# Graph transformer layers with neighbour-list attention, feed-forward and a dense fallback

A Trainium2 kernel in Tile, and a series of changes to it. Each change is traced through the code, then its result is given.

The fast path `by_edges` reads the adjacency rows into short neighbour lists, orders tokens by list length, and attends over gathered key and value rows. `first` projects keys and values tile by tile while the lists are built. `first_queries` then projects queries to `q_d[0]` and already steps the generator `attend`, which `advance` resumes according to a credit. Per layer, `feed_forward` runs on TensorE block by block, while VectorE and Pool work on attention for later blocks and the sync queue loads the next weights. Tiles of one tag share a fixed number of slots, recorded reads and writes order the engines, and flags decide at the end whether the dense path `by_rows` must redo the work.

## The inputs

The reference program's inputs, by name, type and shape:

~~~text
x: float32 [2708, 512]
adj: int32 [2708, 2708]
L0_gnn_Wq: float32 [512, 512]
L0_gnn_bq: float32 [512]
L0_gnn_Wk: float32 [512, 512]
L0_gnn_bk: float32 [512]
L0_gnn_Wv: float32 [512, 512]
L0_gnn_bv: float32 [512]
L0_gnn_Wo: float32 [512, 512]
L0_gnn_bo: float32 [512]
L0_gnn_W1: float32 [2048, 512]
L0_gnn_b1: float32 [2048]
L0_gnn_W2: float32 [512, 2048]
L0_gnn_b2: float32 [512]
L0_gnn_ln1_g: float32 [512]
L0_gnn_ln1_b: float32 [512]
L0_gnn_ln2_g: float32 [512]
L0_gnn_ln2_b: float32 [512]
L1_gnn_Wq: float32 [512, 512]
L1_gnn_bq: float32 [512]
L1_gnn_Wk: float32 [512, 512]
L1_gnn_bk: float32 [512]
L1_gnn_Wv: float32 [512, 512]
L1_gnn_bv: float32 [512]
L1_gnn_Wo: float32 [512, 512]
L1_gnn_bo: float32 [512]
L1_gnn_W1: float32 [2048, 512]
L1_gnn_b1: float32 [2048]
L1_gnn_W2: float32 [512, 2048]
L1_gnn_b2: float32 [512]
L1_gnn_ln1_g: float32 [512]
L1_gnn_ln1_b: float32 [512]
L1_gnn_ln2_g: float32 [512]
L1_gnn_ln2_b: float32 [512]
~~~

## The kernel

This version passes the check below. Parts that the changes do not touch are left out, as marked.

~~~python
from contextlib import ExitStack
import concourse.bass as bass
import concourse.tile as tile
from concourse import mybir
from concourse.masks import make_identity
from concourse._compat import with_exitstack
F32 = mybir.dt.float32
I32 = mybir.dt.int32
U16 = mybir.dt.uint16
BF16 = mybir.dt.bfloat16
AF = mybir.ActivationFunctionType
ALU = mybir.AluOpType
AX = mybir.AxisListType
PSUM = bass.MemoryType.PSUM
DRAM = bass.MemoryType.DRAM
P = 128
DM = 512
NH = 8
DK = DM // NH
FF = 2048
NC = DM // P
NP = NH // 2
NFC = FF // P
TB = 512
KB = 512
EPS = 1e-5
NEG = -1.0e9
LOWEST = -3.0e38
SAFE = 60.0
LIST = 24
SEG = 247
CAPS = (22, 14, 13, 12, 12, 11, 11, 10, 10, 9, 9, 9, 9, 8, 8, 8, 7, 7, 7, 6, 5, 3)
SLOTS = 2
QB = 3
KVB = 5
CXB = 3
AHEAD = 8
XB, XBS = 256, 11
LEAD = 1.3
QT = 6
OWN = 11
EARLY = 3
PACE = (0.62, 0.72)
@with_exitstack
def by_rows(ctx: ExitStack, tc: tile.TileContext, x, xT, adj, layers, out):
    nc = tc.nc
    N = x.shape[0]
    NT = (N + P - 1) // P
    NKB = (N + KB - 1) // KB
    blocks = [(b, min(TB, N - b)) for b in range(0, N, TB)]
    const = ctx.enter_context(tc.tile_pool(name="const", bufs=1))
    big = ctx.enter_context(tc.tile_pool(name="big", bufs=1))
    dram = ctx.enter_context(tc.tile_pool(name="dram", bufs=1, space=DRAM))
    ident = const.tile([P, P], F32, name="ident")
    make_identity(nc, ident)
    mhalf = const.tile([P, 1], F32, name="mhalf")
    nc.gpsimd.memset(mhalf, -0.5)
    qT_d = dram.tile([DM, N], F32, name="qT_d")
    cT_d = dram.tile([DM, N], F32, name="cT_d")
    x1_d = dram.tile([N, DM], F32, name="x1_d")
    x1T_d = dram.tile([DM, N], F32, name="x1T_d")
    def chunked(ap):
        return ap.rearrange("(c p) n -> p c n", p=P)
    def spread(pool, vec, name):
        t = pool.tile([P, DM], F32, name=name)
        nc.sync.dma_start(out=t, in_=vec.to_broadcast([P, DM]))
        return t
    def project(w, srcT):
        kT = big.tile([P, NP, N], F32, tag="kT", name="kT")
        v = big.tile([P, NT, DM], F32, tag="v", name="v")
        with tc.tile_pool(name="pw", bufs=1) as pw, tc.tile_pool(
            name="px", bufs=3
        ) as px, tc.tile_pool(name="pp", bufs=4, space=PSUM) as pp:
            xs = {}
            def load(i):
                b, bw = blocks[i]
                xs[i] = px.tile([P, NC, TB], F32, tag="xg", name="xg")
                nc.sync.dma_start(out=xs[i][:, :, :bw], in_=chunked(srcT)[:, :, b : b + bw])
            load(0)
            wt = {}
            for n in ("Wk", "Wq", "Wv"):
                wt[n] = pw.tile([P, NC, DM], F32, tag=n, name=n)
                nc.sync.dma_start(out=wt[n], in_=chunked(w[n]))
            bk = pw.tile([P, NC], F32, name="bk")
            nc.sync.dma_start(out=bk, in_=w["bk"])
            bq = pw.tile([P, NC], F32, name="bq")
            nc.sync.dma_start(out=bq, in_=w["bq"])
            bv = spread(pw, w["bv"], "bv")
            for i, (b, bw) in enumerate(blocks):
# ... lines 90 to 92 left out
                for m in range(NC):
                    ps = pp.tile([P, TB], F32, tag="ps", name="ps")
# ... lines 95 to 105 left out
                qs = px.tile([P, NC, TB], F32, tag="qs", name="qs", bufs=2)
                for m in range(NC):
                    ps = pp.tile([P, TB], F32, tag="ps", name="ps")
# ... lines 109 to 120 left out
                for t0 in range(0, bw, P):
                    r = min(P, bw - t0)
                    ps = pp.tile([P, TB], F32, tag="ps", name="ps")
# ... lines 124 to 133 left out
    def attend(kT, v):
        with tc.tile_pool(name="aq", bufs=2) as aq, tc.tile_pool(
            name="am", bufs=2
        ) as am, tc.tile_pool(name="asc", bufs=4) as asc, tc.tile_pool(
            name="apt", bufs=6
        ) as apt, tc.tile_pool(name="asm", bufs=4) as asm, tc.tile_pool(
            name="ps_s", bufs=2, space=PSUM
        ) as ps_s, tc.tile_pool(name="ps_t", bufs=2, space=PSUM) as ps_t, tc.tile_pool(
            name="ps_c", bufs=2, space=PSUM
        ) as ps_c:
            ready = {}
            def prepare(t):
                q0, r = t * P, min(P, N - t * P)
                qt = aq.tile([P, NP, P], F32, tag="qt", name="qt")
                nc.sync.dma_start(out=qt[:, :, :r], in_=chunked(qT_d)[:, :, q0 : q0 + r])
                aj = am.tile([P, N], I32, tag="aj", name="aj", bufs=1)
                nc.sync.dma_start(out=aj[:r], in_=adj[q0 : q0 + r, :])
                mk = am.tile([P, N], F32, tag="mk", name="mk")
                nc.vector.tensor_scalar(mk[:r], aj[:r], 0.0, NEG, ALU.is_equal, ALU.mult)
                dg = asm.tile([P, P], F32, tag="dg", name="dg", bufs=1)
# ... lines 154 to 158 left out
            def scores(t, j):
                r = min(P, N - t * P)
                qt, mk = ready[t]
                s = [asc.tile([P, NT * P], F32, tag="s", name="s") for _ in range(2)]
                for a in range(2):
                    nc.gpsimd.memset(s[a][:, N:], 0.0)
                mx = asm.tile([P, 2, NKB], F32, tag="mx", name="mx")
                for c in range(NKB):
                    k0, kw = c * KB, min(KB, N - c * KB)
                    ps = ps_s.tile([P, 2, KB], F32, tag="ps", name="ps")
# ... lines 169 to 188 left out
                nm = asm.tile([P, 2], F32, tag="nm", name="nm")
                nc.vector.tensor_reduce(nm[:r], mx[:r], AX.X, ALU.max, negate=True)
                rs = asm.tile([P, 2], F32, tag="rs", name="rs")
# ... lines 192 to 199 left out
                ri = asm.tile([P, 2], F32, tag="ri", name="ri")
                nc.vector.reciprocal(ri[:r], rs[:r])
                rb = asm.tile([P, 2, DK], F32, tag="rb", name="rb")
                nc.vector.tensor_copy(rb[:r], ri[:r].unsqueeze(2).to_broadcast([r, 2, DK]))
                return s, rb
            def weigh(t, j, s, rb, ct):
                r = min(P, N - t * P)
                cp = ps_c.tile([P, P], F32, tag="cp", name="cp", bufs=1)
                rp = ps_c.tile([P, P], F32, tag="rp", name="rp", bufs=1)
                def flip(g):
                    pts = []
                    n = min(4, NT - g)
                    for a in range(2):
                        tp = ps_t.tile([P, 4, P], F32, tag="tp", name="tp")
                        for i in range(n):
                            nc.tensor.transpose(
                                tp[:, i, :r],
                                s[a][:r, (g + i) * P : (g + i + 1) * P],
                                ident[:r, :r],
                            )
                        pt = apt.tile([P, 4, P], F32, tag="pt", name="pt")
                        if a == 0:
                            nc.vector.tensor_copy(pt[:, :n, :r], tp[:, :n, :r])
                        else:
                            nc.scalar.copy(pt[:, :n, :r], tp[:, :n, :r])
                        pts.append(pt)
                    return g, n, pts
# ... lines 227 to 253 left out
                rt = asm.tile([P, P], F32, tag="rt", name="rt", bufs=2)
                nc.scalar.copy(rt[:, :r], rp[:, :r])
                nc.vector.tensor_tensor(ct[:, j, :r], cp[:, :r], rt[:, :r], ALU.mult)
            def finish(t, j, s, rb, ct):
                weigh(t, j, s, rb, ct)
                if j == NP - 1:
                    q0, r = t * P, min(P, N - t * P)
                    nc.gpsimd.dma_start(out=chunked(cT_d)[:, :, q0 : q0 + r], in_=ct[:, :, :r])
            prepare(0)
            pending = None
            for t in range(NT):
                ct = aq.tile([P, NP, P], F32, tag="ct", name="ct")
# ... lines 266 to 273 left out
    def feed_forward(w, src, dst, dstT):
        w1 = big.tile([P, NC, FF], F32, tag="kT", name="w1")
        w2 = big.tile([P, NFC, DM], F32, tag="v", name="w2")
        with tc.tile_pool(name="fw", bufs=1) as fw, tc.tile_pool(
            name="fx", bufs=2
        ) as fx, tc.tile_pool(name="fh", bufs=NFC) as fh, tc.tile_pool(
            name="fs", bufs=4
        ) as fs, tc.tile_pool(name="ps_o", bufs=2, space=PSUM) as ps_o, tc.tile_pool(
            name="ps_t", bufs=2, space=PSUM
        ) as ps_t, tc.tile_pool(name="ps_f", bufs=3, space=PSUM) as ps_f:
            wo = fw.tile([P, NC, DM], F32, name="wo")
# ... lines 285 to 288 left out
            b1 = fw.tile([P, NFC], F32, name="b1")
            nc.sync.dma_start(out=b1, in_=w["b1"])
            inputs = {}
            def load(i):
                b, bw = blocks[i]
                cg = fx.tile([P, NC, TB], F32, tag="cg", name="cg")
                nc.sync.dma_start(out=cg[:, :, :bw], in_=chunked(cT_d)[:, :, b : b + bw])
                xs = []
                for t0 in range(0, bw, P):
                    r = min(P, bw - t0)
                    xt = fs.tile([P, DM], F32, tag="xt", name="xt", bufs=6)
                    nc.sync.dma_start(out=xt[:r], in_=src[b + t0 : b + t0 + r, :])
                    nc.gpsimd.tensor_tensor(xt[:r], xt[:r], bo[:r], ALU.add)
                    xs.append(xt)
                inputs[i] = (cg, xs)
# ... lines 304 to 313 left out
            def norm(z, r, gain, shift):
                st = fs.tile([P, 6], F32, tag="st", name="st")
                nc.vector.bn_stats(st[:r], z[:r])
                mv = fs.tile([P, 2], F32, tag="mv", name="mv")
                nc.vector.bn_aggr(mv[:r], st[:r])
                va = fs.tile([P, 1], F32, tag="va", name="va")
                nc.vector.tensor_scalar(va[:r], mv[:r, 1:2], EPS, None, ALU.add)
                rd = fs.tile([P, 1], F32, tag="rd", name="rd")
# ... lines 322 to 327 left out
            def flip(z, r, to, t0):
                tp = ps_t.tile([P, NC, P], F32, tag="tp", name="tp")
                for c in range(NC):
                    nc.tensor.transpose(tp[:, c, :r], z[:r, c * P : (c + 1) * P], ident[:r, :r])
                nc.scalar.copy(to[:, :, t0 : t0 + r], tp[:, :, :r])
            def after_attention(i):
# ... lines 334 to 336 left out
                for n, t0 in enumerate(range(0, bw, P)):
                    r = min(P, bw - t0)
                    ps = ps_o.tile([P, DM], F32, tag="po", name="po")
# ... lines 340 to 347 left out
                    h = fs.tile([P, DM], F32, tag="h", name="h", bufs=8)
# ... lines 349 to 352 left out
            def turn(i, hs):
                b, bw = blocks[i]
                hT = fx.tile([P, NC, TB], F32, tag="hT", name="hT")
# ... lines 356 to 360 left out
            def hidden(i, hT):
                b, bw = blocks[i]
                fts = []
                for f in range(NFC):
                    ps = ps_f.tile([P, TB], F32, tag="pf", name="pf")
# ... lines 366 to 373 left out
                    ft = fh.tile([P, TB], F32, tag="ft", name="ft")
# ... lines 375 to 377 left out
            def finish(i, hs, fts):
                b, bw = blocks[i]
                oT = None
                if dstT is not None:
                    oT = fx.tile([P, NC, TB], F32, tag="cg", name="oT")
                for n, t0 in enumerate(range(0, bw, P)):
                    r = min(P, bw - t0)
                    ps = ps_o.tile([P, DM], F32, tag="po", name="po")
                    for f in range(NFC):
                        nc.tensor.matmul(
                            ps[:r],
                            fts[f][:, t0 : t0 + r],
                            w2[:, f, :],
                            start=(f == 0),
                            stop=(f == NFC - 1),
                        )
                    z = fs.tile([P, DM], F32, tag="z", name="z", bufs=3)
                    nc.vector.tensor_tensor(z[:r], ps[:r], hs[n][:r], ALU.add)
                    norm(z, r, g2, e2)
                    nc.gpsimd.dma_start(out=dst[b + t0 : b + t0 + r, :], in_=z[:r])
                    if oT is not None:
                        flip(z, r, oT, t0)
                if oT is not None:
                    nc.gpsimd.dma_start(out=chunked(dstT)[:, :, b : b + bw], in_=oT[:, :, :bw])
# ... lines 402 to 420 left out
def by_edges(ctx: ExitStack, tc: tile.TileContext, x, xT, adj, layers, out, good):
    nc = tc.nc
    N = x.shape[0]
    NT = (N + P - 1) // P
    LW = N - (NT - 1) * P
    NL = len(layers)
# ... lines 427 to 433 left out
    const = ctx.enter_context(tc.tile_pool(name="const", bufs=1))
    dram = ctx.enter_context(tc.tile_pool(name="dram", bufs=1, space=DRAM))
    wts = ctx.enter_context(tc.tile_pool(name="wts", bufs=1))
    rows = ctx.enter_context(tc.tile_pool(name="rows", bufs=1))
    small = ctx.enter_context(tc.tile_pool(name="small", bufs=4))
    dn = ctx.enter_context(tc.tile_pool(name="dn", bufs=2))
    ps_a = ctx.enter_context(tc.tile_pool(name="ps_a", bufs=1, space=PSUM))
    ps_f = ctx.enter_context(tc.tile_pool(name="ps_f", bufs=2, space=PSUM))
    ps = ctx.enter_context(tc.tile_pool(name="ps", bufs=4, space=PSUM))
    own = {}
    at = None
    ident = const.tile([P, P], F32, name="ident")
    make_identity(nc, ident)
    ones = const.tile([P, P], F32, name="ones")
    nc.gpsimd.memset(ones, 1.0)
    mhalf = const.tile([P, 1], F32, name="mhalf")
    nc.gpsimd.memset(mhalf, -0.5)
    idx = const.tile([P, NT, LIST], I32, name="idx")
    minus = const.tile([P, NT, LIST], F32, name="minus")
    ident_i = const.tile([P, NT], I32, name="ident_i")
    flags = const.tile([P, 4 + NL], F32, name="flags")
    nc.vector.memset(flags, 1.0)
    kv_d = [dram.tile([N, 2 * DM], F32, name=f"kv_d{n}") for n in range(NL)]
    q_d = [dram.tile([N, DM], F32, name=f"q_d{n}") for n in range(NL)]
    q_own = dram.tile([N, DM], F32, name="q_own")
    zT_d = [None] + [dram.tile([NT, P, NC, P], F32, name=f"zT_d{n}") for n in range(1, NL)]
    xb_d = [None] + [dram.tile([N, DM], F32, name=f"xb_d{n}") for n in range(1, NL)]
    rec_d = dram.tile([N, 32], F32, name="rec_d")
    def chunked(ap):
        return ap.rearrange("(c p) n -> p c n", p=P)
    def matrix(w, name, tag):
        src = chunked(w[name])
        t = wts.tile([P, src.shape[1], src.shape[2]], F32, tag=tag, name=tag)
        k = max(1, src.shape[1] // 4)
        for c in range(0, src.shape[1], k):
            nc.sync.dma_start(out=t[:, c : c + k, :], in_=src[:, c : c + k, :])
        return t
    def row(w, name, tag=None):
        t = rows.tile([P, DM], F32, tag=tag or name, name=name)
        nc.sync.dma_start(out=t, in_=w[name].to_broadcast([P, DM]))
        return t
    def given_column(w, name):
        t = small.tile([P, NC], F32, tag=name, name=name, bufs=1)
        nc.sync.dma_start(out=t, in_=w[name])
        return t
    def turned_row(col, name, scale):
        t = rows.tile([P, DM], F32, tag=name, name=name)
        dg = dn.tile([P, NC, P], F32, tag="row", name="dg", bufs=3)
        for c in range(NC):
            nc.vector.tensor_scalar(
                dg[:, c, :], ident, col[:, c : c + 1], scale, ALU.mult, ALU.mult
            )
        yield t
        pr = ps.tile([P, DM], F32, tag="g", name="pr")
        for c in range(NC):
            nc.tensor.matmul(pr[:, c * P : (c + 1) * P], ones, dg[:, c, :], start=True, stop=True)
        nc.vector.tensor_copy(t, pr)
    def project(xs, r, wm, name):
        o = ps.tile([P, DM], F32, tag="g", name=name)
        for c in range(NC):
            nc.tensor.matmul(o[:r], xs(c), wm[:, c, :], start=(c == 0), stop=(c == NC - 1))
        return o
    def finish(steps):
        for _ in steps:
            pass
    def column(w, name):
        t = small.tile([P, NC], F32, tag=name, name=name, bufs=1)
        nc.sync.dma_start(out=t, in_=w[name].rearrange("o (c p) -> p (o c)", p=P))
        return t
    def size(g):
        return min(P, N - g * P)
    def lists_of(pa):
        codes = [pa.tile([P, N], F32, tag=f"code{i}", name="code", bufs=1) for i in range(2)]
        def halves(code, kind, i):
            return code.bitcast(kind).rearrange("p (n two) -> p n two", two=2)[:, :, i]
# ... lines 509 to 516 left out
        diag = pa.tile([P, P], I32, tag="diag", name="diag", bufs=1)
        nc.gpsimd.tensor_copy(diag, ident)
        parts = [(m, min(SEG, N - m)) for m in range(0, N, SEG)]
        eighth = pa.tile([P, NT, len(parts)], F32, tag="eighth", name="eighth", bufs=1)
        nc.gpsimd.memset(eighth[:, NT - 1, :], 0.0)
        top = pa.tile([P, NT, LIST], F32, tag="top", name="top", bufs=1)
        nc.gpsimd.memset(top[:, NT - 1, :], 0.0)
        rec = pa.tile([P, NT, 32], F32, tag="rec", name="rec", bufs=1)
# ... lines 525 to 532 left out
        by = pa.tile([P, LIST], F32, tag="by", name="by", bufs=1)
# ... lines 534 to 540 left out
        tri = pa.tile([P, P], F32, tag="tri", name="tri", bufs=1)
# ... lines 542 to 550 left out
        new = pa.tile([P, NT, 32], F32, tag="new", name="new", bufs=1)
# ... lines 552 to 557 left out
        full = []
        def kept():
            t, tops = full.pop(0)
            nc.gpsimd.tensor_copy(eighth[: size(t), t, :], tops[: size(t), :, 7])
        def lists(t):
            q0, r = t * P, size(t)
            aj = pa.tile([P, N], I32, tag="aj", name="aj")
# ... lines 565 to 572 left out
            tops = pa.tile([P, len(parts), 8], F32, tag="tops", name="tops", bufs=3)
# ... lines 574 to 577 left out
            for k in range(0, LIST, 8):
                nc.vector.max(out=top[:r, t, k : k + 8], in_=left[:r])
                if k + 8 < LIST:
                    cb = pa.tile([P, len(parts) * 8], F32, tag="cb", name="cb")
# ... lines 582 to 588 left out
        def counted():
            while full:
                kept()
            big = lambda name: pa.tile([P, NT, LIST], F32, tag=name, name=name, bufs=1)
# ... lines 593 to 595 left out
            count = pa.tile([P, NT], F32, tag="count", name="count", bufs=1)
# ... lines 597 to 613 left out
            a2 = pa.tile([P, 2, LIST], F32, tag="sum0", name="sum0", bufs=1)
# ... lines 615 to 621 left out
            a = pa.tile([P, LIST], F32, tag="sum1", name="sum1", bufs=1)
            nc.vector.tensor_tensor(a, a2[:, 0, :], a2[:, 1, :], ALU.add)
            run = pa.tile([P, LIST], F32, tag="run0", name="run0", bufs=1)
# ... lines 625 to 627 left out
            while step < LIST:
                nxt = pa.tile([P, LIST], F32, tag=f"run{k}", name=f"run{k}", bufs=1)
# ... lines 630 to 637 left out
            most = pa.tile([P, 1], F32, tag="most", name="most", bufs=1)
# ... lines 639 to 642 left out
        def ranked(hot, before, half):
            at = pa.tile([P, NT], F32, tag="at", name="at", bufs=1)
            for h in range(2):
                ts = slice(h * half, (h + 1) * half)
                pr = ps.tile([P, DM], F32, tag="g", name="pr")
# ... lines 648 to 669 left out
            ranks = pa.tile([P, NT], I32, tag="ranks", name="ranks", bufs=1)
# ... lines 671 to 690 left out
            for load in (back, rest):
                for move in moved:
                    tc.add_manual_dep(
# ... lines 694 to 701 left out
        def listed():
            nc.vector.tensor_scalar(idx, new[:, :, :LIST], 1.0, 1.0, ALU.max, ALU.subtract)
            nc.vector.tensor_scalar(minus, new[:, :, :LIST], 0.0, NEG, ALU.is_equal, ALU.mult)
        return lists, counted, ranked, listed
    def first(w, meanwhile):
        xg = []
        def load():
            i = len(xg)
            b = i % XBS * XB
            bw = min(XB, N - b)
            t = wts.tile([P, NC, XB], F32, tag=f"w1_{5 + i % 3}", name="xg")
            nc.sync.dma_start(out=t[:, :, :bw], in_=chunked(xT)[:, :, b : b + bw])
            xg.append(t)
        def tokens(t, again):
            i, c0 = t * P // XB, t * P % XB
            if c0 == 0 and len(xg) < 2 * XBS:
                load()
            xs = xg[i + again * XBS]
            return lambda c: xs[:, c, c0 : c0 + size(t)]
        cols = given_column(w, "bq"), given_column(w, "bk")
        load()
        wk = matrix(w, "Wk", "wk")
        turning = turned_row(cols[1], "bk", 1.0)
        bk = next(turning)
        finish(turning)
        wv = matrix(w, "Wv", "wv")
        pa = tc.tile_pool(name="pa", bufs=2)
        lists, counted, ranked, listed = lists_of(pa.__enter__())
        done, before = 0, None
        for t in range(NT):
            r = size(t)
            xs = tokens(t, 0)
            kv = wts.tile([P, 2 * DM], F32, tag=f"w2_{5 + t % 3}", name="kvs")
            k = project(xs, r, wk, "k")
            nc.vector.tensor_tensor(kv[:r, :DM], k[:r], bk[:r], ALU.add)
            v = project(xs, r, wv, "v")
            nc.scalar.copy(kv[:r, DM:], v[:r])
            if before:
                nc.scalar.dma_start(**before)
            before = dict(out=kv_d[0][t * P : t * P + r, :], in_=kv[:r])
            if t == 0:
                load()
            while done < min(NT, 1 + LEAD * t):
                lists(done)
                done += 1
                if done == NT:
                    counts = counted()
            meanwhile(t)
            if t == NT - 2:
                ranked(*counts)
            if t == QT:
                wq = matrix(w, "Wq", "wq")
                turning = turned_row(cols[0], "bq", DK**-0.5)
                bq = next(turning)
                finish(turning)
        nc.scalar.dma_start(**before)
        return bq, wq, listed, pa, tokens
    def first_queries(bq, wq, listed, pa, tokens, meanwhile):
        nonlocal at
        xrs = [own_rows(g) for g in blocks[0]]
        made = []
        def written():
            t, qs = made.pop(0)
            if t + 2 < NT:
                out = q_d[0][t * P : (t + 2) * P, :].rearrange("(two p) c -> p two c", p=P)
                nc.sync.dma_start(out=out, in_=qs)
                return
            for i in range(2):
                r = size(t + i)
                nc.sync.dma_start(out=q_d[0][(t + i) * P : (t + i) * P + r, :], in_=qs[:r, i])
        for t in range(NT):
            r = size(t)
            q = project(tokens(t, 1), r, wq, "q")
            if t % 2 == 0:
                qs = wts.tile([P, 2, DM], F32, tag=f"w2_{5 + t // 2 % 3}", name="qs")
                made.append((t, qs))
            nc.vector.scalar_tensor_tensor(
                qs[:r, t % 2], q[:r], DK**-0.5, bq[:r], ALU.mult, ALU.add
            )
            if len(made) > 2:
                written()
            if t == OWN - 1:
                listed()
                pa.__exit__(None, None, None)
                at = ctx.enter_context(tc.tile_pool(name="at", bufs=2))
                for g in blocks[0]:
                    own[g] = at.tile([P, DM], F32, tag="q", name="q", bufs=QB)
                to = dict(own)
                next(ahead)
            if t in (OWN, OWN + 2):
                k = (t - OWN) // 2
                zTs = [turned_own(g, xr) for g, xr in zip(blocks[k], xrs)]
                for g, xr, zT in zip(blocks[k], xrs, zTs):
                    own_query(g, zT, to.get(g, xr), bq, wq)
                    advance(0.5)
                xrs = [own_rows(g) for g in blocks[1]] if k == 0 else []
            meanwhile(t)
        while made:
            written()
    def own_rows(g):
        r = size(g)
        xr = dn.tile([P, DM], F32, tag="row", name="xr", bufs=3)
        gather(xr[:r], x, ident_i[:r, g : g + 1])
        return xr
    def turned_own(g, xr):
        zT = dn.tile([P, NC, P], F32, tag="cT", name="zT", bufs=3)
        flip(xr, size(g), zT[:, :, : size(g)])
        return zT
    def own_query(g, zT, to, bq, wq):
        r = size(g)
        q = project(lambda c: zT[:, c, :r], r, wq, "q")
        nc.vector.scalar_tensor_tensor(to[:r], q[:r], DK**-0.5, bq[:r], ALU.mult, ALU.add)
        if g in blocks[1]:
            nc.sync.dma_start(out=q_own[g * P : g * P + r, :], in_=to[:r])
    def checked():
        sc = at.tile([P, LIST, NH], F32, tag="sc", name="checks", bufs=2)
        sc = sc.rearrange("p s h -> p (s h)")
        longer, most, least = sc[:, :NT], sc[:, NT : NT + 1], sc[:, NT + 1 : NT + 3]
        nc.vector.memset(least, 0.0)
        for g in range(NT):
            nc.gpsimd.tensor_copy(longer[:, g : g + 1], minus[:, g, CAPS[g] : CAPS[g] + 1])
        nc.vector.tensor_reduce(most, longer, AX.X, ALU.max)
        nc.vector.tensor_scalar(flags[:, 1:2], most, 0.0, None, ALU.is_lt)
        nc.vector.tensor_reduce(least[:, 0:1], minus[:, : NT - 1, 0], AX.X, ALU.min)
        nc.vector.tensor_copy(least[:LW, 1:2], minus[:LW, NT - 1, 0:1])
        nc.vector.tensor_scalar(flags[:, 2:4], least, 0.0, None, ALU.is_equal)
    def fetch(n, to, table, g):
        r = size(g)
        if n == 0:
            gather(to[:r], table, ident_i[:r, g : g + 1])
        else:
            nc.sync.dma_start(out=to[:r], in_=table[g * P : g * P + r, :])
    def gather(to, table, s):
        nc.gpsimd.indirect_dma_start(
            out=to,
# ... lines 837 to 842 left out
    def asked(n, g):
        r = size(g)
        if g in own:
            return own.pop(g)
        q = at.tile([P, DM], F32, tag="q", name="q", bufs=QB)
        if n == 0 and g not in blocks[1]:
            gather(q[:r], q_d[0], ident_i[:r, g : g + 1])
        else:
            table = q_own if n == 0 else q_d[n]
            nc.sync.dma_start(out=q[:r], in_=table[g * P : g * P + r, :])
        return q
    def chunks_of(g):
        S = CAPS[g]
        k = (S + SLOTS - 1) // SLOTS
        cuts = [-(-S * i // k) for i in range(k + 1)]
        return [(g, a, b - a) for a, b in zip(cuts, cuts[1:])]
    class Tile:
        def __init__(self, g, q):
            self.g, self.r, self.q = g, size(g), q
            self.sc = at.tile([P, LIST, NH], F32, tag="sc", name="sc", bufs=2)
            self.p = at.tile([P, LIST, NH], F32, tag="p", name="p", bufs=2)
            self.acc = None
        def weights(self, kv, s0, c):
            r = self.r
            nc.vector.tensor_tensor(
                kv[:r, :c, :DM],
                kv[:r, :c, :DM],
                self.q[:r].unsqueeze(1).to_broadcast([r, c, DM]),
                ALU.mult,
            )
            nc.vector.tensor_reduce(
                self.sc[:r, s0 : s0 + c, :],
                kv[:r, :c, :DM].rearrange("p s (h d) -> p s h d", d=DK),
                AX.X,
                ALU.add,
            )
        def weigh(self, kv, s0, c):
            r, g, p = self.r, self.g, self.p
            if s0 == 0:
                self.acc = at.tile([P, SLOTS, DM], F32, tag="acc", name="acc", bufs=2)
# ... lines 883 to 907 left out
        def sums(self, peak):
# ... lines 909 to 922 left out
            su = small.tile([P, NH], F32, tag="su", name="su")
# ... lines 924 to 928 left out
        def divided(self):
            r = self.r
            cx = at.tile([P, DM], F32, tag="cx", name="cx", bufs=CXB)
# ... lines 932 to 937 left out
    def loads(n):
        ready = []
        for g, s0, c in (chunk for g in order for chunk in chunks_of(g)):
            r = size(g)
            kv = at.tile([P, SLOTS, 2 * DM], F32, tag="kv", name="kv", bufs=KVB)
# ... lines 943 to 948 left out
    def norm(z, r, gain, shift):
        st = small.tile([P, 6], F32, tag="st", name="st")
        nc.vector.bn_stats(st[:r], z[:r])
        mv = small.tile([P, 2], F32, tag="mv", name="mv")
        nc.vector.bn_aggr(mv[:r], st[:r])
        va = small.tile([P, 1], F32, tag="va", name="va")
        nc.vector.tensor_scalar(va[:r], mv[:r, 1:2], EPS, None, ALU.add)
        rd = small.tile([P, 1], F32, tag="rd", name="rd")
# ... lines 957 to 961 left out
    def flip(z, r, to, shift=None):
        tp = ps.tile([P, NC, P], F32, tag="g", name="tp")
        for c in range(NC):
            nc.tensor.transpose(tp[:, c, :r], z[:r, c * P : (c + 1) * P], ident[:r, :r])
        if shift is None:
            nc.scalar.copy(to, tp[:, :, :r])
            return
        for c in range(NC):
            nc.scalar.activation(
                to[:, c, :], tp[:, c, :r], AF.Identity, bias=shift[:, c : c + 1]
            )
    class Layer:
        def __init__(self, n, w):
            self.n, self.w, self.w1, self.w2, self.due = n, w, [], [], None
        def load_first(self):
            w = self.w
            self.wo = matrix(w, "Wo", "wo")
            self.bv = column(w, "bv")
            if self.n == 0:
                self.bo = row(w, "bo")
            self.g1 = row(w, "ln1_g")
            self.nb2 = column(w, "b2")
            nc.vector.tensor_scalar(self.nb2, self.nb2, -1.0, None, ALU.mult)
            self.b1 = small.tile([P, NFC], F32, tag="b1", name="b1", bufs=2)
            nc.sync.dma_start(out=self.b1, in_=w["b1"])
        def load_w1(self, j):
            t = wts.tile([P, NC, 2 * P], F32, tag=f"w1_{j}", name="w1")
            nc.sync.dma_start(
                out=t, in_=chunked(self.w["W1"])[:, :, 2 * P * j : 2 * P * (j + 1)]
            )
            self.w1.append(t)
        def load_w2(self, j):
            t = wts.tile([P, 2, DM], F32, tag=f"w2_{j}", name="w2")
            nc.sync.dma_start(out=t, in_=chunked(self.w["W2"])[:, 2 * j : 2 * j + 2, :])
            self.w2.append(t)
        def load_second(self, temp):
            w = self.w
            def sum_of(one, tag, other):
                t, u = row(w, one, tag), temp()
                nc.sync.dma_start(out=u, in_=other.to_broadcast([P, DM]))
                nc.vector.tensor_tensor(t, t, u, ALU.add)
                return t
            self.e1b2 = sum_of("ln1_b", "e1b2", w["b2"])
            self.g2 = row(w, "ln2_g")
            if self.n == NL - 1:
                self.e2 = row(w, "ln2_b", "e2")
            else:
                self.e2 = sum_of("ln2_b", "e2", layers[self.n + 1]["bo"])
        def load_next(self):
            nxt = layers[self.n + 1]
            self.cols = given_column(nxt, "bq"), given_column(nxt, "bk")
            self.nbo = column(nxt, "bo")
            nc.vector.tensor_scalar(self.nbo, self.nbo, -1.0, None, ALU.mult)
        def preloaded(self, tiles):
            both = at.tile([P, SLOTS, 2 * DM], F32, tag="kv", name="zTs", bufs=KVB)
            both = both.rearrange("p s (two c t) -> p (s two) c t", two=2, t=P)
            for i, g in enumerate(tiles):
                nc.sync.dma_start(out=both[:, i], in_=zT_d[self.n][g])
            return [(g, both[:, i]) for i, g in enumerate(tiles)]
        def queries(self, tiles):
            zTs = []
            for i in range(len(tiles) + 1):
                while len(zTs) < min(i + 2, len(tiles)):
                    zT = dn.tile([P, NC, P], F32, tag="cT", name="zT", bufs=3)
                    nc.sync.dma_start(out=zT, in_=zT_d[self.n][tiles[len(zTs)]])
                    zTs.append(zT)
                yield
                if i < len(tiles):
                    self.query(tiles[i], zTs[i])
            self.kept()
            yield
        def query(self, g, zT):
            r = size(g)
            q = project(lambda c: zT[:, c, :r], r, self.wq, "q")
            qs = dn.tile([P, DM], F32, tag="row", name="qs", bufs=3)
            nc.vector.scalar_tensor_tensor(
                qs[:r], q[:r], DK**-0.5, self.bq[:r], ALU.mult, ALU.add
            )
            self.kept()
            self.due = (g, qs)
        def kept(self):
            if self.due:
                g, qs = self.due
                r = size(g)
                nc.sync.dma_start(out=q_d[self.n][g * P : g * P + r, :], in_=qs[:r])
            self.due = None
        def attended(self, block, got):
            cTs, hs = [], []
            for g in block:
                r = size(g)
                cx = got.pop(g)
                cT = dn.tile([P, NC, P], F32, tag="cT", name="cT", bufs=3)
                flip(cx, r, cT[:, :, :r], self.bv)
                xb = dn.tile([P, DM], F32, tag="row", name="xb", bufs=3)
                fetch(self.n, xb, x if self.n == 0 else xb_d[self.n], g)
                cTs.append((g, r, cT, xb))
            yield
            for g, r, cT, xb in cTs:
                o = project(lambda c: cT[:, c, :r], r, self.wo, "o")
                h = dn.tile([P, DM], F32, tag="h", name="h", bufs=4)
                nc.vector.tensor_tensor(h[:r], o[:r], xb[:r], ALU.add)
                if self.n == 0:
                    nc.vector.tensor_tensor(h[:r], h[:r], self.bo[:r], ALU.add)
                norm(h, r, self.g1, self.e1b2)
                hs.append(h)
                yield
            yield hs
        def turned(self, block, hs):
            hT = dn.tile([P, NC, 2 * P], F32, tag="hT", name="hT", bufs=1)
            c0 = 0
            for g, h in zip(block, hs):
                r = size(g)
                flip(h, r, hT[:, :, c0 : c0 + r], self.nb2)
                c0 += r
            return hT
        def feed_forward(self, block, hs, hT):
            w = sum(size(g) for g in block)
            accs = [ps_a.tile([P, DM], F32, tag=f"a{i}", name=f"a{i}") for i in range(len(block))]
# ... lines 1080 to 1092 left out
            for f in range(NFC):
                pf = ps_f.tile([P, 2 * P], F32, tag="f", name="pf")
# ... lines 1095 to 1102 left out
                ft = dn.tile([P, 2 * P], F32, tag="ft", name="ft", bufs=4)
# ... lines 1104 to 1127 left out
        def keys_values(self, block, zs):
            n = self.n + 1
            kvs = at.tile([P, SLOTS, 2 * DM], F32, tag="kv", name="kvs", bufs=KVB)
            zTs = []
            for g, z in zip(block, zs):
                r = size(g)
                zT = dn.tile([P, NC, P], F32, tag="cT", name="zT", bufs=3)
# ... lines 1135 to 1164 left out
    NB = len(blocks)
    order = [g for block in blocks for g in block]
    def attend(n, got):
        peak = small.tile([P, NT], F32, tag="peak", name="peak", bufs=1)
        nc.vector.memset(peak, 0.0)
        loaded = loads(n)
        steps = [(g, s0, c, i) for g in order for i, (_, s0, c) in enumerate(chunks_of(g))]
        kv = next(loaded)
        yield 0.0
        q = asked(n, order[0])
        done = []
        for k in range(len(steps) + 3):
            if k < len(steps):
                g, s0, c, i = steps[k]
                if i == 0:
                    t = Tile(g, q)
                if k > 0:
                    kv = next(loaded)
                t.weights(kv, s0, c)
                if i == 1 and g != order[-1]:
                    q = asked(n, order[order.index(g) + 1])
                done.append((t, kv, s0, c, i + 1 == len(chunks_of(g))))
            if 0 < k <= len(steps):
                t1, kv, s0, c, _ = done[k - 1]
                t1.weigh(kv, s0, c)
            if 1 < k <= len(steps) + 1 and done[k - 2][-1]:
                done[k - 2][0].sums(peak)
            if k > 2 and done[k - 3][-1]:
                t3 = done[k - 3][0]
                got[t3.g] = t3.divided()
            yield steps[k][2] / SLOTS if k < len(steps) else 0.5
        nc.vector.tensor_reduce(flags[:, 4 + n : 5 + n], peak, AX.X, ALU.max)
        nc.vector.tensor_scalar(
            flags[:, 4 + n : 5 + n], flags[:, 4 + n : 5 + n], SAFE, None, ALU.is_le
        )
    credit = 0.0
    def advance(more):
        nonlocal credit
        credit = min(credit + more, 1.5)
        while credit > 0 and len(got) < CXB - 1:
            cost = next(ahead, None)
            if cost is None:
                break
            credit -= cost
    def through(k):
        while blocks[k][-1] not in got:
            next(ahead)
    got = {}
    ahead = attend(0, got)
    early = {}
    def beside_keys(t):
        if t == NT - 5:
            now.load_first()
        if t == NT - 4:
            now.load_second(temp)
        while t > NT - 5 and len(now.w2) < min(5, 2 * (t + 5 - NT)):
            now.load_w1(len(now.w1))
            now.load_w2(len(now.w2))
    def beside_queries(t):
        if t > OWN:
            advance(1.0 if t < NT - 4 else 0.6)
        if t == NT - 4:
            through(0)
            early[0] = now.attended(blocks[0], got)
            next(early[0])
        if t == NT - 3:
            for _ in blocks[0]:
                next(early[0])
    def temp():
        return dn.tile([P, DM], F32, tag="h", name="temp", bufs=4)
    with tc.manual_schedule(engines={mybir.EngineType.Pool}):
        made = first(layers[0], beside_keys)
        with tc.manual_schedule(engines={mybir.EngineType.DVE}):
            first_queries(*made, beside_queries)
    for j in range(len(now.w1), NFC // 2):
        now.load_w1(j)
        now.load_w2(j)
    behind, pool = None, []
    for n in range(NL):
        last = n == NL - 1
        nxt = None if last else Layer(n + 1, layers[n + 1])
        if n > 0:
            streamed = now.queries([g for block in blocks[4:AHEAD] for g in block])
            next(streamed)
            while pool:
                now.query(*pool.pop(0))
            got = {}
            ahead = attend(n, got)
            next(ahead)
            through(0)
            now.load_second(temp)
            now.load_w2(NFC // 2 - 1)
            for _ in range(2 * (AHEAD - 4) - 2):
                next(streamed)
            early[n] = now.attended(blocks[0], got)
            next(early[n])
            for _ in blocks[0]:
                next(early[n])
            finish(streamed)
        *_, hs = early[n]
        hT = now.turned(blocks[0], hs)
        turning = projecting = None
        for k, block in enumerate(blocks):
            more = k + 1 < NB
# ... lines 1269 to 1272 left out
            for f, zs in enumerate(now.feed_forward(block, hs, hT)):
                if f == NFC:
                    break
                if f in (5, 6) and behind:
                    next(behind)
                    if f == 6:
                        for _ in behind:
                            advance(1.0)
                        behind = None
                if more and f == 10:
                    through(k + 1)
                    projecting = now.attended(blocks[k + 1], got)
                    next(projecting)
                if more and f == 11:
                    for hs_next in projecting:
                        advance(0.5)
                advance(pace)
                if f in (0, 3, 7, 9):
                    next(asking, None)
                if more and f == NFC - 1:
                    finish(asking)
                    hT = now.turned(blocks[k + 1], hs_next)
                if not last:
                    if (k, f) == (0, 10):
                        now.load_next()
                        now.kv = [matrix(nxt.w, "Wk", "wk")]
                    if (k, f) == (0, 14):
                        now.kv.append(matrix(nxt.w, "Wv", "wv"))
                    if (k, f) == (3, 2):
                        now.wq = matrix(nxt.w, "Wq", "wq")
                    if f == 1 and k in (1, 3):
                        i, name, scale = (1, "bk", 1.0) if k == 1 else (0, "bq", DK**-0.5)
                        turning = turned_row(now.cols[i], name, scale)
                        rows_of = now if k == 1 else nxt
                        setattr(rows_of, name, next(turning))
                    if f == 3 and k in (1, 3):
                        finish(turning)
                if not last and not more:
                    if f % 2:
                        nxt.load_w1(f // 2)
                        if f > 2:
                            nxt.load_w2(f // 2 - 1)
                    if f == 6:
                        nxt.load_first()
                    if f in (7, 9):
                        pool += nxt.preloaded(blocks[f - 7] + blocks[f - 6])
            if not last:
                behind = now.keys_values(block, zs)
            if more:
                hs = hs_next
        finish(ahead)
        if last:
            checked()
        else:
            nxt.wq = now.wq
            for _ in range(2):
                nxt.query(*pool.pop(0))
            nxt.kept()
            for g in order[:2]:
                own[g] = asked(n + 1, g)
            finish(behind)
            behind = None
            now = nxt
    held = small.tile([P, 1], F32, tag="held", name="held", bufs=1)
    nc.vector.tensor_reduce(held, flags, AX.X, ALU.min)
    pr = ps.tile([P, DM], F32, tag="g", name="pr")
    nc.tensor.matmul(pr[:1, :1], ones[:, :1], held, start=True, stop=True)
    nc.vector.tensor_copy(good, pr[:1, :1])
def gnn_transformer(tc: tile.TileContext, x, xT, adj, layers, out):
    nc = tc.nc
    with tc.tile_pool(name="result", bufs=1) as result:
        good = result.tile([1, 1], F32, name="good")
        by_edges(tc, x, xT, adj, layers, out, good)
        redo = result.tile([1, 1], I32, name="redo")
        nc.vector.tensor_scalar(redo, good, P - 0.5, None, ALU.is_lt)
# ... lines 1348 to 1350 left out
_MATRICES = ("Wq", "Wk", "Wv", "Wo", "W1", "W2")
_COLUMNS = ("bq", "bk", "b1")
_ROWS = ("bv", "bo", "b2", "ln1_g", "ln1_b", "ln2_g", "ln2_b")
def kernel(**inputs):
# ... lines 1355 to 1361 left out
    def given(name, a):
        a = _np.ascontiguousarray(a)
        arrays[name] = a
        return nc.dram_tensor(name, a.shape, _mybir.dt.from_np(a.dtype), kind="ExternalInput").ap()
# ... lines 1366 to 1378 left out
    out = nc.dram_tensor("out_0", x.shape, _mybir.dt.float32, kind="ExternalOutput").ap()
# ... lines 1380 to 1384 left out
~~~

## The check

Each version is built for the chip and then run in the instruction-level simulator with its race detector on. The run must end, and the outputs must be finite and agree with the reference within bounds. A version can fail by a data race (a PSUM bank conflict among them), a semaphore race, a deadlock, NaN or inf, wrong values, a read of memory that it has not written, or a refusal by the build. The simulator fills memory that was never written with NaN and refuses most reads of bytes that still belong to an earlier tile. Tile gives a tile its slot at its first write; tiles of one tag take their slots in the order in which the code first writes them, while other ready work may be reordered; a deadlock over slots is found when the kernel is built.

## Change 1, to the kernel above

~~~diff
--- before.py
+++ after.py
@@ -1178,6 +1178,8 @@
                 g, s0, c, i = steps[k]
                 if i == 0:
                     t = Tile(g, q)
+                    at_g = order.index(g)
+                    q = asked(n, order[at_g + 1]) if at_g + 1 < NT else None
                 if k > 0:
                     kv = next(loaded)
                 t.weights(kv, s0, c)
@@ -1213,11 +1215,11 @@
     ahead = attend(0, got)
     early = {}
     def beside_keys(t):
-        if t == NT - 5:
+        if t == NT - 10:
             now.load_first()
-        if t == NT - 4:
+        if t == NT - 8:
             now.load_second(temp)
-        while t > NT - 5 and len(now.w2) < min(5, 2 * (t + 5 - NT)):
+        if t > NT - 8 and len(now.w2) < 5:
             now.load_w1(len(now.w1))
             now.load_w2(len(now.w2))
     def beside_queries(t):
~~~

The change makes attend also ask for the next tile's query at a tile's first chunk, keeping the existing ask at i == 1, and moves the loads in beside_keys earlier. Two things are to be checked: whether every row that the ask at i == 1 reads from q_d[0] or q_own has been written by then, and whether the QB slots of tag "q" cover both asks per tile.

At t = 10 `next(ahead)` runs attend up to `yield 0.0`. At t = 11 the first `advance(0.5)` runs step 0, which pops order[0] and, by the new line, order[1] from own. A first chunk holds 2 slots and costs 1.0, so credit is -0.5, then 0 after the second `advance(0.5)`. At t = 12 `advance(1.0)` runs step 1. The smallest cap, 3, still makes two chunks, so i == 1 and order[1] is asked for again.

own no longer has it, and it lies in blocks[0], so `asked` gathers from q_d[0]. `written()` runs when made holds three pairs; by t = 12 it has stored the pairs of t = 0, 2, 4, 6 and 8, tiles 0 to 9. The gather follows ident_i, which groups tokens by list length, not by row, so it also takes rows of later tiles. Their stores stand later in the code and cannot precede it.

For the slots, the first copy asked for has no reader and frees after its write. The current tile, that copy and the second copy fit QB = 3. The gather moves DRAM rows not yet written.

Verdict: it produces NaN or inf.

Result: the version produced NaN or inf.

~~~text
NonfiniteError: q_d0_103 has 41984 nan elements, 64.0625% of the runs that the gather moves
~~~

## Change 2, to the kernel above

~~~diff
--- before.py
+++ after.py
@@ -784,16 +784,12 @@
                 listed()
                 pa.__exit__(None, None, None)
                 at = ctx.enter_context(tc.tile_pool(name="at", bufs=2))
-                for g in blocks[0]:
-                    own[g] = at.tile([P, DM], F32, tag="q", name="q", bufs=QB)
-                to = dict(own)
                 next(ahead)
             if t in (OWN, OWN + 2):
                 k = (t - OWN) // 2
                 zTs = [turned_own(g, xr) for g, xr in zip(blocks[k], xrs)]
                 for g, xr, zT in zip(blocks[k], xrs, zTs):
-                    own_query(g, zT, to.get(g, xr), bq, wq)
-                    advance(0.5)
+                    own_query(g, k, xr, zT, bq, wq)
                 xrs = [own_rows(g) for g in blocks[1]] if k == 0 else []
             meanwhile(t)
         while made:
@@ -807,12 +803,15 @@
         zT = dn.tile([P, NC, P], F32, tag="cT", name="zT", bufs=3)
         flip(xr, size(g), zT[:, :, : size(g)])
         return zT
-    def own_query(g, zT, to, bq, wq):
+    def own_query(g, k, xr, zT, bq, wq):
         r = size(g)
         q = project(lambda c: zT[:, c, :r], r, wq, "q")
+        to = xr if k else at.tile([P, DM], F32, tag="q", name="q", bufs=QB)
         nc.vector.scalar_tensor_tensor(to[:r], q[:r], DK**-0.5, bq[:r], ALU.mult, ALU.add)
-        if g in blocks[1]:
+        if k:
             nc.sync.dma_start(out=q_own[g * P : g * P + r, :], in_=to[:r])
+        else:
+            own[g] = to
     def checked():
         sc = at.tile([P, LIST, NH], F32, tag="sc", name="checks", bufs=2)
         sc = sc.rearrange("p s h -> p (s h)")
@@ -1213,11 +1212,11 @@
     ahead = attend(0, got)
     early = {}
     def beside_keys(t):
-        if t == NT - 5:
+        if t == NT - 10:
             now.load_first()
-        if t == NT - 4:
+        if t == NT - 8:
             now.load_second(temp)
-        while t > NT - 5 and len(now.w2) < min(5, 2 * (t + 5 - NT)):
+        if t > NT - 8 and len(now.w2) < 5:
             now.load_w1(len(now.w1))
             now.load_w2(len(now.w2))
     def beside_queries(t):
~~~

The change allocates the first block's query tiles inside own_query and enters them in own there, drops the advance(0.5) calls between them, and moves the loads in beside_keys earlier. Two things are to be checked: whether own holds both tiles of blocks[0] before attend resumes and calls asked, and whether q_own's rows are written before attend asks for a tile of blocks[1].

`next(ahead)` at t = 10 stops attend at `yield 0.0`, before `q = asked(n, order[0])`. At t = 11 both own_query calls with k = 0 take a tile of tag "q", write `to[:r]` and set `own[g] = to`. Nothing resumes attend between them, and beside_queries advances only for `t > OWN`, so t = 12 is its first call. By then own holds both tiles of blocks[0], in two of the QB = 3 slots.

At t = 12 credit rises to 1.0. Step 0 pops order[0]; its chunk has 2 slots and costs 2 / SLOTS = 1.0, so credit returns to 0. With i == 0 it asks for no further tile. At t = 13 both own_query calls with k = 1 store their rows to q_own before `meanwhile(t)` reaches step 1, the first ask at i == 1. Each load from q_own therefore follows the stores in the code, and the recorded dependency makes it wait for them.

The earlier weight loads write w1_0 to w1_4 and w2_0 to w2_4, while `first` uses only numbers 5 to 7 of these tags; load_first and load_second write tags that `first` does not use.

Verdict: it passes the check.

Result: the version passed the check.

## Change 3, to the kernel above

~~~diff
--- before.py
+++ after.py
@@ -1213,11 +1213,11 @@
     ahead = attend(0, got)
     early = {}
     def beside_keys(t):
-        if t == NT - 5:
+        if t == NT - 10:
             now.load_first()
-        if t == NT - 4:
+        if t == NT - 8:
             now.load_second(temp)
-        while t > NT - 5 and len(now.w2) < min(5, 2 * (t + 5 - NT)):
+        if t > NT - 8 and len(now.w2) < 5:
             now.load_w1(len(now.w1))
             now.load_w2(len(now.w2))
     def beside_queries(t):
~~~

The change makes beside_keys call load_first and load_second several token tiles earlier and spreads the first five w1 and w2 pieces over one pair per tile. Two things are to be checked: whether the slots these loads write are disjoint from, or released by, the tiles that first still uses, and whether every w1 and w2 piece is loaded exactly once and in index order.

`first` takes wts tags wk, wv, wq, w1_5 to w1_7 (`5 + i % 3`) and w2_5 to w2_7 (`5 + t % 3`), the bq and bk tags of rows and small, dn tag "row" and PSUM tag "g"; the lists live in pa. load_first writes wo, bv, bo, ln1_g, b2 and b1. load_second writes e1b2, ln2_g and e2 and draws at most two temporaries from the four slots of "h", which `first` never uses. The early pieces write w1_0 to w1_4 and w2_0 to w2_4. The two sets share no tag, so moving the loads overwrites nothing.

`t > NT - 8` holds for the seven calls t = NT - 7 to NT - 1. Each adds one pair while `len(now.w2) < 5`, with the list lengths as indices, so pieces 0 to 4 come in order and the last two calls add none. Then `for j in range(len(now.w1), NFC // 2)` loads 5, 6 and 7, whose first writes wait for the earlier holders' release. `now.load_w2(NFC // 2 - 1)` stands under `if n > 0`, so layer 0 has eight of each, once.

Verdict: it passes the check.

Result: the version passed the check.
